# A change to a kernel

A Trainium2 kernel in raw Bass. Each change is traced through the code before it is run; then its result is given, and at the end why.

## The inputs

From the reference program:

~~~python
kernel_name = 'mk_sandwich_d1_jaxref_r2_46a774'
_drawn_inputs = setup_inputs
def setup_inputs(seed: int=0):
    np.random.seed(seed)
    _w = jnp.asarray
    def _L0_attn_setup():
        import jax, jax.numpy as jnp
        import numpy as np
        from jax import lax
        B, T, D, H = (4, 2048, 512, 16)
        d = D // H
        key = jax.random.key(seed)
        k0, k1, k2, k3, k4 = jax.random.split(key, 5)
        s = 1.0 / np.sqrt(D)
        x = jax.random.normal(k0, (B, T, D), dtype=jnp.float32)
        Wv = jax.random.normal(k1, (D, D), dtype=jnp.float32) * s
        Wo = jax.random.normal(k2, (D, D), dtype=jnp.float32) * s
        Wg = jax.random.normal(k3, (H, D), dtype=jnp.float32) * s
        Wb = jax.random.normal(k4, (H, D), dtype=jnp.float32) * s
        return {'x': x, 'Wv': Wv, 'Wo': Wo, 'Wg': Wg, 'Wb': Wb}
    _L0_attn_in = _L0_attn_setup()
    def _L0_ffn_setup():
        import jax, jax.numpy as jnp
        import numpy as np
        LN_EPS = 0.001
        EPS = 1e-05
        QB = 128.0
        def ste_round(x):
            return x + jax.lax.stop_gradient(jnp.round(x) - x)
        key = jax.random.key(seed)
        k1, k2 = jax.random.split(key)
        x = jax.random.normal(k1, (4, 4096, 512), dtype=jnp.float32)
        weight = jax.random.normal(k2, (512, 512), dtype=jnp.float32) * 0.02
        ln_gamma = jnp.ones((512,), dtype=jnp.float32)
        ln_beta = jnp.zeros((512,), dtype=jnp.float32)
        return {'x': x, 'weight': weight, 'ln_gamma': ln_gamma, 'ln_beta': ln_beta}
    _L0_ffn_in = _L0_ffn_setup()
    _d = {'L0_attn_x': _L0_attn_in['x'], 'L0_attn_Wv': _L0_attn_in['Wv'], 'L0_attn_Wo': _L0_attn_in['Wo'], 'L0_attn_Wg': _L0_attn_in['Wg'], 'L0_attn_Wb': _L0_attn_in['Wb'], 'L0_ffn_weight': _L0_ffn_in['weight'], 'L0_ffn_ln_gamma': _L0_ffn_in['ln_gamma'], 'L0_ffn_ln_beta': _L0_ffn_in['ln_beta']}
    _x0 = _d['L0_attn_x']
    _d['L0_attn_x'] = jax.random.normal(jax.random.fold_in(jax.random.key(seed), 1), (4, 4096, 512), dtype=_x0.dtype)
    del _x0
    return _d
def setup_inputs(seed=0):
    import zlib
    import numpy as np
    out = dict(_drawn_inputs(seed))
    spreads = {'L0_ffn_ln_gamma': (1.0, 0.2), 'L0_ffn_ln_beta': (0.0, 0.1)}
    factors = {}
    for name, (base, spread) in spreads.items():
        noise = np.random.default_rng([zlib.crc32(name.encode()), seed]).standard_normal(out[name].shape)
        drawn = base * np.exp(spread * noise) if base else spread * noise
        out[name] = jnp.asarray(drawn.astype(out[name].dtype))
    for name, factor in factors.items():
        out[name] = (out[name] * factor).astype(out[name].dtype)
    return out
~~~

## The kernel

This version passes the check below. Parts that the changes do not touch are left out, as marked.

~~~python
from contextlib import ExitStack
import concourse.bass as bass
from concourse import mybir
ALU = mybir.AluOpType
ACT = mybir.ActivationFunctionType
AX_X = mybir.AxisListType.X
F32 = mybir.dt.float32
F16 = mybir.dt.float16
I32 = mybir.dt.int32
RMAX = bass.bass_isa.ReduceOp.max
RADD = bass.bass_isa.ReduceOp.add
P = 128
B, T, D, H = 4, 4096, 512, 16
HD = D // H
C = P // B
KB = D // P
HB = P // HD
NT = T // C
BODY = 8
# ... lines 20 to 25 left out
G = 4
NG = NT // G
PARTS3 = ((0, 0), (0, 1), (1, 0))
def setup(nc, io, k):
    with ExitStack() as ctx:
# ... lines 31 to 56 left out
        banks = [ctx.enter_context(nc.psum_tensor(f"sbank{i}", [P, D], F32)) for i in range(2)]
# ... lines 58 to 110 left out
        def _(pe):
            pe.wait_ge(ident_s, 2)
            for n, (name, kb) in enumerate(turns):
# ... lines 114 to 117 left out
                for ob in range(KB):
                    last = pe.transpose(banks[n % 2][:, P * ob:P * ob + P],
# ... lines 120 to 123 left out
            for kb in range(KB):
                last = pe.transpose(banks[0][:, 2 * H * kb:2 * H * kb + 2 * H],
# ... lines 126 to 130 left out
        def _(act):
            act.wait_ge(scale_s, 4)
            for n, (name, kb) in enumerate(turns):
                act.wait_ge(turned, n + 1)
                c = names.index(name)
                nc.scalar.activation(wt[name][:, kb, :], banks[n % 2][:, :], ACT.Identity,
                                     scale=down[:, c:c + 1]).then_inc(scaled, 1)
            act.wait_ge(turned, len(turns) + 1)
            nc.scalar.activation(wt_g[:, :, :].rearrange("p k n -> p (k n)"), banks[0][:, 0:KB * 2 * H], ACT.Identity,
                                 scale=down[:, 2:3]).then_inc(scaled, 1)
# ... lines 141 to 205 left out
LAG_STATS = 12
LAG_VAR = 11
LAG_XHAT = 10
LAG_TURN = 9
LAG_NORM = 8
LAG_V = 7
LAG_GRAM = 6
LAG_KEYS = 1
LAG_PART = -1
LAG_OUT = -2
LAG_Y = -3
LAG_RES = -4
LAG_STATS2 = -5
LAG_Z = -6
LAG_MAX = -7
FIRST, LAST = -LAG_LOAD, NT - 1 - LAG_MAX
def attention(nc, io, k):
    with ExitStack() as ctx:
# ... lines 224 to 229 left out
        x_in = sb("x_in", [P, 4, D])
        x_res = sb("x_res", [P, 2, D])
        ln_sum = sb("ln_sum", [P, 2])
        ln_mean = sb("ln_mean", [P, 4, 2])
        ln_var = sb("ln_var", [P, 2])
        ln_sc = sb("ln_sc", [P, 2, 4])
        unread = {(n, m): sb(f"unread_{n}_{m}", [P, D]) for n, m in (("ln", "sum"), ("ln", "var"))}
        x_hat = sb("x_hat", [P, 4, D])
        x_part = sb("x_part", [P, 2, 2, D], F16)
        x_sq = sb("x_sq", [P, 2, D])
        xt = sb("xt", [P, 4, 2, KB, P], F16)
# ... lines 241 to 246 left out
        val = sb("val", [P, 8, D])
# ... lines 248 to 251 left out
        key = sb("key", [P, 2, D])
# ... lines 253 to 257 left out
        b_mask = sb("b_mask", [P, C, H])
        gram = sb("gram", [P, C, H])
        m_t = sb("m_t", [P, C, 2, H])
# ... lines 261 to 263 left out
        err = sb("err", [P, 2, D])
        state = sb("state", [P, 2, D])
        pred = sb("pred", [P, D])
        o_g = sb("o_g", [P, D])
        o_part = sb("o_part", [P, 2, 2, D], F16)
        ot = sb("ot", [P, 2, 2, KB, P], F16)
        y_var = sb("y_var", [P, 2])
        y_sc = sb("y_sc", [P, 2, 4])
        x1 = sb("x1", [P, 4, D])
        z_sum = sb("z_sum", [P, 2])
        z_mean = sb("z_mean", [P, 4, 2])
        z_var = sb("z_var", [P, 2])
        z_veps = sb("z_veps", [P, 2])
        ps_elim = [bank(f"ps_elim{i}") for i in range(2)]
        ps_zn, ps_v = bank("ps_zn"), bank("ps_v")
        ps_gram, ps_chain, ps_s, ps_y = bank("ps_gram"), bank("ps_chain"), bank("ps_s"), bank("ps_y")
        ps_xt = ps_gram[:, :].bitcast(F16)
        ps_ot = ps_gram
        ps_g = ps_v
        MULT = 2 * P
        x_loaded = [sem(f"x_loaded{i}") for i in range(4)]
# ... lines 285 to 306 left out
        def on(base, step, lag):
            n = times(base, BODY, step + lag)
            return n, (step + lag) % BODY, not isinstance(n, int) or 0 <= n < NT
        def upto(count):
            return min(count, NT) if isinstance(count, int) else count
        def times(base, many, more):
            return more if base is None else base * many + more
        def wait(eng, semaphore, count):
            if not isinstance(count, int) or count > 0:
                eng.wait_ge(semaphore, count)
        def quads(base, step, lag):
            return times(base, BODY // 4, (step + lag) // 4)
# ... lines 319 to 336 left out
        def _(sp):
            def step(base, j):
# ... lines 339 to 346 left out
                if live:
# ... lines 348 to 350 left out
                    sp.dma_start(gate[0:P:C, l, :], gates[C - 1:P:C, (l - 1) % 8, H:2 * H]).then_inc(gate_done[l], 16)
                n, l, live = on(base, j, LAG_GRAM)
                if live:
                    wait(sp, s["gates_done"], n + 1)
                    sp.dma_start(gate[1:P, l, :], gates[0:P - 1, l, H:2 * H]).then_inc(s["gate_moved"], 16)
                n, l, live = on(base, j, LAG_KEYS)
                if live:
# ... lines 358 to 360 left out
                    wait(sp, s["turned_psum"], n)
# ... lines 362 to 364 left out
                n, l, live = on(base, j, LAG_V)
                if live:
                    if isinstance(n, int) and n == 0:
                        sp.wait_ge(s["kbd_zero"], 1)
                    wait(sp, s["kt_done"], n + 1)
# ... lines 370 to 373 left out
                if live:
                    wait(sp, s["x1_done"], n - 1)
                    sp.dma_start(tile(x_res, l % 2), rows(io["x"], base, j, LAG_Y)).then_inc(res_loaded[l % 2], 16)
                n, l, live = on(base, j, LAG_STATS2)
                if live:
                    wait(sp, s["x1_done"], n + 1)
                    sp.dma_start(k["x1_dram"][bass.ds(n, 1), :, :].rearrange("a p d -> (a p) d"),
                                 x1[:, l % 4, :]).then_inc(x1_stored[l % 4], 16)
# ... lines 382 to 385 left out
        def _(pool):
            pool.memset(state[:, 0, :], 0.0).then_inc(s["state_done"], 1)
            pool.memset(key_bd[:, :, :, :], 0.0).then_inc(s["keybd_zero"], 1)
            pool.memset(kbd[:, :, :, :, :], 0.0).then_inc(s["kbd_zero"], 1)
            pool.memset(gates[:, BODY - 1, :], 0.0).then_inc(s["first_gate"], 1)
            def step(base, j):
                n, l, live = on(base, j, LAG_XHAT)
                if live:
                    wait(pool, s["ln_var"], n + 1)
                    wait(pool, s["sq_done"], n - 1)
                    sc = ln_sc[:, l % 2, :]
                    pool.tensor_tensor(sc[:, 2:3], ln_var[:, l % 2:l % 2 + 1], k["ln_eps"][:, :], ALU.add).then_inc(s["ln_veps"], 1)
                    wait(pool, s["ln_veps"], n + 1)
                    pool.tensor_tensor(sc[:, 0:1], sc[:, 2:3], k["neg_half"][:, :], ALU.pow).then_inc(s["ln_rstd"], 1)
                    wait(pool, s["ln_rstd"], n + 1)
                    pool.tensor_tensor(sc[:, 1:2], ln_mean[:, l % 4, 0:1], sc[:, 0:1], ALU.mult).then_inc(s["ln_scale"], 1)
                n, l, live = on(base, j, LAG_STATS2)
                if live:
                    wait(pool, s["x1_done"], n + 1)
                    wait(pool, s["z_var"], n - 3)
                    pool.tensor_tensor(z_mean[:, l % 4, :], z_sum[:, l % 2:l % 2 + 1].to_broadcast([P, 2]), k["mean_scales"][:, :],
                                       ALU.mult).then_inc(s["z_mean"], 1)
                n, l, live = on(base, j, LAG_V)
                if live:
                    wait(pool, s["rn_done"], n + 1)
                    wait(pool, s["keyt_done"], n - 1)
                    wait(pool, s["kt_psum"], n - 1)
                    wait(pool, s["keyb_done"], n - 1)
                    pool.tensor_tensor(heads(key[:, l % 2, :]), heads(x_hat[:, l % 4, :]), spread(rn[:, l % 2, :]),
                                       ALU.mult).then_inc(s["key_done"], 1)
                n, l, live = on(base, j, LAG_GRAM)
                if live:
                    wait(pool, s["gates_done"], n + 1)
                    wait(pool, s["mt_done"], n)
                    wait(pool, s["s_psum"], n - 7)
                    beta = gates[:, l, 0:H]
                    pool.tensor_tensor(b_mask[:, :, :], beta.unsqueeze(1).to_broadcast([P, C, H]),
                                       k["neg_mask"][:, :].unsqueeze(2).to_broadcast([P, C, H]), ALU.mult).then_inc(s["bmask_done"], 1)
                    pool.tensor_tensor(heads(key_b[:, l, :]), heads(key[:, l % 2, :]), spread(beta),
                                       ALU.mult).then_inc(s["keyb_done"], 1)
                n, l, live = on(base, j, LAG_STATS)
                if live:
                    wait(pool, s["ln_sums"], n + 1)
                    wait(pool, s["ln_var"], n - 3)
                    pool.tensor_tensor(ln_mean[:, l % 4, :], ln_sum[:, l % 2:l % 2 + 1].to_broadcast([P, 2]), k["mean_scales"][:, :],
                                       ALU.mult).then_inc(s["ln_mean"], 1)
                n, l, live = on(base, j, LAG_RES)
                if live:
                    wait(pool, s["y_var"], n + 1)
                    wait(pool, s["x1_done"], n - 1)
                    sc = y_sc[:, l % 2, :]
# ... lines 437 to 449 stand in the diff
                    wait(pool, s["z_done"], n - 1)
                    kept = k["z_scale"][:, 2 * n:2 * n + 2]
                    pool.tensor_scalar(z_veps[:, l % 2:l % 2 + 1], z_var[:, l % 2:l % 2 + 1], 1.0 + FFN_LN_EPS, LN_EPS * FFN_LN_EPS,
                                       ALU.mult, ALU.add).then_inc(s["z_veps"], 1)
                    wait(pool, s["z_veps"], n + 1)
# ... lines 455 to 460 stand in the diff
                    wait(pool, s["rn0_done"], n + 1)
                    pool.tensor_tensor(t[:, 0, :], y, y, ALU.mult).then_inc(s["rn_sq"], 1)
                    wait(pool, s["rn_sq"], n + 1)
                    pool.tensor_tensor(t[:, 1, :], t[:, 0, :], ss[:, l % 2, :], ALU.mult).then_inc(s["rn_half"], 1)
                    wait(pool, s["rn_half"], n + 1)
                    pool.tensor_scalar(t[:, 2, :], t[:, 1, :], -0.5, 1.5, ALU.mult, ALU.add).then_inc(s["rn_three"], 1)
# ... lines 467 to 490 stand in the diff
                    wait(pool, gate_done[l], eights(base, j, 0) * 16 + 16)
                    pool.tensor_tensor(heads(o_g[:, :]), heads(pred[:, :]), spread(gate[:, l, :]),
                                       ALU.mult).then_inc(s["o_done"], 1)
            run(step)
# ... lines 495 to 500 stand in the diff
                    wait(act, s["ln_sums"], n)
                    wait(act, s["z_var"], upto(j - 1 + LAG_STATS2 + 1))
# ... lines 503 to 526 stand in the diff
                    wait(act, s["ln_sums"], upto(j + LAG_STATS + 1))
                    wait(act, s["z_mean"], n + 1)
                    wait(act, s["z_veps"], n - 1)
                    nc.scalar.activation(unread["ln", "sum"][:, :], x1[:, l % 4, :], ACT.Square, scale=D ** -0.5, bias=z_mean[:, l % 4, 1:2],
                                         accum_out=z_var[:, l % 2:l % 2 + 1]).then_inc(s["z_var"], 1)
                n, l, live = on(base, j, LAG_VAR)
                if live:
                    wait(act, s["ln_var"], n)
                    wait(act, s["y_var"], upto(j + LAG_RES + 1))
                    wait(act, s["ln_mean"], n + 1)
                    wait(act, s["ln_veps"], n - 1)
                    nc.scalar.activation(unread["ln", "var"][:, :], x_in[:, l % 4, :], ACT.Square, scale=D ** -0.5, bias=ln_mean[:, l % 4, 1:2],
                                         accum_out=ln_var[:, l % 2:l % 2 + 1]).then_inc(s["ln_var"], 1)
                n, l, live = on(base, j, LAG_XHAT)
                if live:
                    wait(act, s["ln_scale"], n + 1)
                    act.wait_ge(x_loaded[l % 4], quads(base, j, LAG_XHAT) * 16 + 16)
                    wait(act, s["xlo_done"], n - 3)
                    wait(act, s["key_done"], n - 3)
# ... lines 546 to 551 stand in the diff
                    wait(act, s["ss_sum"], n - 1)
                    nc.scalar.activation(x_sq[:, l % 2, :], x_in[:, l % 4, :], ACT.Square,
                                         scale=sc[:, 0:1], bias=sc[:, 1:2]).then_inc(s["sq_done"], 1)
                n, l, live = on(base, j, 0)
                if live:
                    wait(act, s["err_psum"], n + 1)
# ... lines 558 to 574 stand in the diff
                    wait(act, s["g_psum"], n - 3)
# ... lines 576 to 592 stand in the diff
                    wait(act, s["rn0_done"], n)
                    nc.scalar.activation(ss_ln[:, :], ss[:, l % 2, :], ACT.Ln, scale=float(2 ** LN_SHIFT)).then_inc(s["ln_done"], 1)
                    wait(act, s["ln_done"], n + 1)
# ... lines 596 to 607 stand in the diff
                    wait(act, s["gden_done"], n - 1)
                    nc.scalar.activation(g_exp[:, l % 2, :], ps_g[:, 0:2 * H], ACT.Exp,
                                         scale=k["gate_unit"][:, 0:1]).then_inc(s["gexp_done"], 1)
# ... lines 611 to 625 stand in the diff
        def _(dve):
            def pair(base, j, ahead):
                q = j // 2 + ahead
                return times(base, BODY // 2, q), base is not None or 0 <= q < NT // 2, q % 2, times(base, BODY // 4, q // 2)
            def systems(base, j):
                q, live, r, _ = pair(base, j, 2)
                if live and j % 2 == 0:
                    wait(dve, s["mt_done"], q * 2 + 2)
                    wait(dve, s["tt_done"], q - 1)
                    dve.transpose(sys[:, r, :, :], m_t[:, :, :, :].rearrange("p i a h -> p i (a h)")).then_inc(s["sys_done"], 1)
            def diagonal(base, j):
                q, live, r, _ = pair(base, j, 2)
                if live and j % 2 == 0:
                    dve.wait_ge(s["sys_done"], q + 1)
                    flat = sys[:, r, :, :].rearrange("p i k -> p (i k)")
                    dve.memset(flat[:, 0:C * C:C + 1], 1.0).then_inc(s["diag_done"], 1)
            def columns(j):
                return (1, 8) if j % 2 == 0 else (8, HALF)
            def factors(r, c, lo, hi):
                return ps_elim[r][:, MULT:MULT + (C - 1 - lo) * (hi - lo)].rearrange("p (i k) -> p i k", k=hi - lo)
            def multipliers(base, j):
                lo, hi = columns(j)
                for (q, live, r, before), lo, hi in ((pair(base, j, 1), lo + HALF - 1, hi + HALF - 1), (pair(base, j, 2), lo, hi)):
# ... lines 649 to 655 left out
            def solve(base, j, part):
                lo, hi = columns(j)
                mine = range(lo + (hi - lo) * part // 3, lo + (hi - lo) * (part + 1) // 3)
                for c in mine:
                    old = (pair(base, j, 1), c + HALF - 1, lo + HALF - 1, hi + HALF - 1)
                    young = (pair(base, j, 2), c, lo, hi)
                    for (q, live, r, before), c, first, end in (old, young):
# ... lines 663 to 671 left out
                        dve.tensor_tensor(tmp, factors(r, c, first, end)[:, c - first:C - 1 - first, c - first:c - first + 1].to_broadcast(shape),
                                          sys[:, r, c:c + 1, 0:c].to_broadcast(shape), ALU.mult).then_inc(elim_prod[r], 1)
# ... lines 674 to 680 left out
            def solved(base, j):
                q, live, r, before = pair(base, j, 1)
                if live and j % 2 == 1:
                    dve.wait_ge(elim_done[r], before * (C - 2) + (C - 2))
                    wait(dve, s["err_psum"], q * 2 - 2)
                    dve.transpose(t_t[:, r, :, :, :].rearrange("p i a h -> p i (a h)"), sys[:, r, :, :]).then_inc(s["tt_done"], 1)
            dve.memset(k["z_ends"][:, 0, :], -3.0e38).then_inc(s["max_done"], 1)
            dve.memset(k["z_ends"][:, 1, :], 3.0e38).then_inc(s["min_done"], 1)
            def step(base, j):
# ... lines 690 to 698 left out
                if live:
                    wait(dve, s["pred_psum"], n + 1)
                    wait(dve, s["v_done"], n + 1)
                    wait(dve, s["err_psum"], n)
                    dve.tensor_tensor(rhs[:, :], val[:, l, :], ps_chain[:, :], ALU.subtract).then_inc(s["rhs_done"], 1)
# ... lines 704 to 709 left out
                n, l, live = on(base, j, LAG_RES)
                if live:
                    wait(dve, s["z_done"], n - 3)
                    if not isinstance(n, int) or n >= 4:
                        dve.wait_ge(x1_stored[l % 4], quads(base, j, LAG_RES) * 16)
# ... lines 715 to 717 left out
                    dve.scalar_tensor_tensor(out=x1[:, l % 4, :], in0=ps_y[:, :], scalar=y_sc[:, l % 2, 0:1], in1=x_res[:, l % 2, :],
                                             op0=ALU.mult, op1=ALU.add, accum_out=z_sum[:, l % 2:l % 2 + 1]).then_inc(s["x1_done"], 1)
                solve(base, j, 1)
                n, l, live = on(base, j, LAG_MAX)
                if live:
                    wait(dve, s["z_done"], n + 1)
                    dve.wait_ge(s["max_done"], n + 1)
                    dve.tensor_tensor(k["z_ends"][:, 0, :], ps_zn[:, :], k["z_ends"][:, 0, :], ALU.max).then_inc(s["max_done"], 1)
                    dve.wait_ge(s["min_done"], n + 1)
                    dve.tensor_tensor(k["z_ends"][:, 1, :], ps_zn[:, :], k["z_ends"][:, 1, :], ALU.min).then_inc(s["min_done"], 1)
                n, l, live = on(base, j, LAG_V)
                if live:
                    wait(dve, s["key_done"], n + 1)
                    wait(dve, s["pred_psum"], n - 7)
                    wait(dve, s["gram_psum"], n - 7)
                    dve.transpose(key_t[:, l, :, :], heads(key[:, l % 2, :])).then_inc(s["keyt_done"], 1)
                solve(base, j, 2)
                n, l, live = on(base, j, LAG_V)
                if live:
                    wait(dve, s["gden_done"], n + 1)
                    wait(dve, gate_done[(l + 1) % 8], eights(base, j, LAG_V + 1) * 16)
                    wait(dve, s["keyb_done"], n - 7)
                    wait(dve, s["o_done"], n - 7)
# ... lines 741 to 744 left out
        def _(pe):
            def blocks(half):
                for h in range(half * H // 2, (half + 1) * H // 2):
                    for b in range(B):
                        yield h, slice(C * b, C * b + C), slice(HD * h, HD * h + HD)
            def chain_ready(base, j):
                n, l, live = on(base, j, 0)
                if live:
                    wait(pe, s["err_done"], n)
                    wait(pe, s["state_done"], n + 1)
                    pe.wait_ge(keybd_loaded[n % 2], 16 * B * (n // 2 + 1))
            def error_ready(base, j):
                n, l, live = on(base, j, 0)
                if live:
                    wait(pe, s["tt_done"], times(base, BODY // 2, j // 2 + 1))
                    wait(pe, s["rhs_done"], n + 1)
            def gram_ready(base, j):
                n, l, live = on(base, j, LAG_GRAM)
                if live:
                    wait(pe, s["ot_done"], upto(j - 1 + LAG_OUT + 1))
                    wait(pe, s["xt_done"], upto(times(base, BODY, j + LAG_TURN)))
                    wait(pe, kbd_loaded[l % 2], halves(base, j, LAG_GRAM) * (16 * HB) + 16 * HB)
            def update_ready(base, j):
                n, l, live = on(base, j, 0)
                if live:
                    wait(pe, s["keyb_done"], n + 1)
                    wait(pe, s["err_done"], n + 1)
            def project(out, lhs, weights, steps):
                for i in steps:
                    kb, (a, w) = i // 3, PARTS3[i % 3]
                    last = pe.matmul(out, lhs[:, a, kb, :], weights[:, w, kb, :], start=(i == 0), stop=(i == 3 * KB - 1))
                return last
            WHOLE = 3 * KB
            SHARE = WHOLE // 4
            def step(base, j):
                n, l, live = on(base, j, 0)
                v, v_l, v_live = on(base, j, LAG_V)
                m, m_l, m_live = on(base, j, LAG_GRAM)
                def value(first, end):
                    if v_live:
                        return project(ps_v[:, :], xt[:, v_l % 4], k["wv"], range(first, end))
                def predict():
                    if live:
                        for g in range(KB):
                            for i in range(HB):
                                h = HB * g + i
                                out = ps_chain[HD * i:HD * i + HD, P * g:P * g + P]
                                last = pe.matmul(out, state[:, l % 2, HD * h:HD * h + HD], key_bd[:, :, h, :], start=True, stop=True)
                        last.then_inc(s["turned_psum"], 1)
                def turn_back():
                    if live:
                        wait(pe, s["turned_done"], n + 1)
                        for g in range(KB):
                            last = pe.transpose(ps_chain[:, P * g:P * g + P], rhs[:, P * g:P * g + P], k["ident"][:, :])
                        last.then_inc(s["pred_psum"], 1)
                def solve_error(half):
                    if live:
                        for h, q, e in blocks(half):
                            last = pe.matmul(ps_chain[q, e], t_t[q, l // 2 % 2, :, l % 2, h], rhs[q, e], start=True, stop=True)
                        return last
# ... lines 805 to 811 stand in the diff
                            q = slice(C * b, C * b + C)
# ... lines 813 to 832 stand in the diff
                    wait(pe, s["ot_done"], upto(j - 1 + LAG_OUT + 1))
                    if not on(base, j, LAG_GRAM)[2]:
                        wait(pe, s["xt_done"], n)
                    wait(pe, s["xlo_done"], n + 1)
                    for a in range(2):
                        for kb in range(KB):
# ... lines 839 to 844 stand in the diff
                    if y_live:
                        return project(ps_y[:, :], ot[:, y_l % 2], k["wo"], range(first, end))
                def update(half):
                    if live:
                        for h, q, e in blocks(half):
# ... lines 850 to 870 stand in the diff
                    wait(pe, s["xt_done"], upto(j + LAG_TURN + 1))
                    wait(pe, s["gram_done"], upto(j + LAG_GRAM + 1))
                    wait(pe, s["olo_done"], n + 1)
                    for a in range(2):
                        for kb in range(KB):
# ... lines 876 to 890 stand in the diff
FLAG_T = 2
FLAG_CLIP = 1
FBODY = 8
def feed_forward(nc, io, k):
    with ExitStack() as ctx:
        def sb(name, shape, dt=F32):
            return ctx.enter_context(nc.sbuf_tensor(name, shape, dt))
        def sem(name):
            return ctx.enter_context(nc.semaphore(name))
        top = sb("f_top", [P, 1])
        ends_g = sb("f_ends_g", [P, 2, D])
        ends = sb("f_ends", [P, 2, D])
        top_all = sb("f_top_all", [P, 1])
        topmost = sb("f_topmost", [1, 1])
        ones = sb("f_ones", [1, P])
        inv = sb("f_inv", [P, 1])
        q_scale = sb("q_scale", [P, 1])
        gb = sb("f_gb", [P, 2 * KB])
        unit = sb("f_unit", [P, 1])
        down = sb("f_down", [P, 1])
        y_eps = sb("y_eps", [P, 1])
        unit_t = sb("f_unit_t", [P, 1])
        x1 = sb("f_x1", [P, FBODY, G, D])
# ... lines 914 to 916 left out
        xq = sb("f_xq", [P, 2, 2, KB, G * P], F16)
        unread = sb("f_unread", [P, D])
        y_var = sb("f_y_var", [P, 2 * G])
        y_veps = sb("f_y_veps", [P, 2 * G])
        y_rstd = sb("f_y_rstd", [P, 2 * G])
        res = sb("f_res", [P, 2, G, D])
        ps_z = [ctx.enter_context(nc.psum_tensor(f"ps_z{i}", [P, G * P], F32)) for i in range(KB)]
        ps_f = [ctx.enter_context(nc.psum_tensor(f"ps_f{i}", [P, D], F32)) for i in range(G)]
# ... lines 925 to 932 left out
        def on(step, lag):
            g = step + lag
            return g, g % FBODY, 0 <= g < NG
        def wait(eng, semaphore, count):
            if count > 0:
                eng.wait_ge(semaphore, count)
        block = ctx.enter_context(nc.Block())
        @block.sync
        def _(sp):
            def step(j):
                g, r, live = on(j, FLAG_LOAD)
                if live:
                    wait(sp, s["f_res"], (g - (FBODY - 1)) * G)
                    sp.dma_start(x1[:, r, :, :], k["x1_dram"][g * G:g * G + G, :, :].rearrange("g p d -> p g d"))\
# ... lines 947 to 957 left out
        def _(pool):
            pool.wait_ge(s["f_unit"], 3)
            def rstd(j, lag, i):
                g, r, live = on(j, lag)
                if live:
# ... lines 963 to 965 left out
                    pool.tensor_tensor(y_veps[:, m:m + 1], y_var[:, m:m + 1], y_eps[:, 0:1], ALU.add).then_inc(s["f_veps"], 1)
                    pool.wait_ge(s["f_veps"], n + 1)
                    wait(pool, s["f_res"], n - 2 * G + 1)
                    pool.tensor_tensor(y_rstd[:, m:m + 1], y_veps[:, m:m + 1], k["neg_half"][:, 0:1],
# ... lines 970 to 975 left out
        def _(act):
            act.wait_ge(s["f_gb"], 1)
            def inputs(j, lag, blocks):
                g, r, live = on(j, lag)
                for kb in blocks if live else ():
# ... lines 981 to 983 left out
                    nc.scalar.activation(u[:, kb, :], ps_z[kb][:, :], ACT.Identity, scale=gb[:, kb:kb + 1],
                                         bias=gb[:, KB + kb:KB + kb + 1]).then_inc(s["f_u"], 1)
            def squares(j, lag, i):
                g, r, live = on(j, lag)
                if live:
# ... lines 989 to 992 left out
                    nc.scalar.activation(unread[:, :], ps_f[i][:, :], ACT.Square, scale=D ** -0.5,
                                         accum_out=y_var[:, m:m + 1]).then_inc(s["f_var"], 1)
# ... lines 995 to 1010 left out
        def _(dve):
# ... lines 1012 to 1038 left out
            def output(j, lag, i):
                g, r, live = on(j, lag)
                if live:
                    n, m = g * G + i, (g * G + i) % (2 * G)
                    if i == 0 and g >= 2:
                        dve.wait_ge(stored[r % 2], (g - r % 2) * (8 * B))
                    dve.wait_ge(s["f_rstd"], n + 1)
                    dve.scalar_tensor_tensor(out=res[:, r % 2, i, :], in0=ps_f[i][:, :], scalar=y_rstd[:, m:m + 1], in1=x1[:, r, i, :],
                                             op0=ALU.mult, op1=ALU.add).then_inc(s["f_res"], 1)
            def norm(j, tiles):
                g, r, live = on(j, FLAG_Z)
                for i in tiles if live else ():
# ... lines 1051 to 1053 left out
                    sc = k["z_scale"][:, (g * G + i) * 2:(g * G + i) * 2 + 2]
# ... lines 1055 to 1075 left out
        def _(pe):
# ... lines 1077 to 1081 left out
            def turn(j, kb):
                g, r, live = on(j, FLAG_T)
                if live:
# ... lines 1085 to 1087 left out
                    for i in range(G):
                        last = pe.transpose(ps_z[kb][:, P * i:P * i + P], z[:, r % 2, i, P * kb:P * kb + P], k["ident"][:, :])
                    last.then_inc(s["f_zt"], 1)
            def step(j):
                g, r, live = on(j, 0)
                for i in range(G):
                    if live:
# ... lines 1095 to 1097 left out
                        for m in range(2 * KB):
                            kb, a = m // 2, m % 2
                            last = pe.matmul(ps_f[i][:, :], xq[:, r % 2, a, kb, P * i:P * i + P], k["wq"][:, kb, :],
# ... lines 1101 to 1104 left out
def build(nc, x, Wv, Wo, Wg, Wb, Wf, gamma, beta, out):
    io = dict(x=x, Wv=Wv, Wo=Wo, Wg=Wg, Wb=Wb, Wf=Wf, gamma=gamma, beta=beta, out=out)
    with ExitStack() as ctx:
        def sb(name, shape, dt=F32):
            return ctx.enter_context(nc.sbuf_tensor(name, shape, dt))
        k = dict(
            ident=sb("ident", [P, P]), ident_half=sb("ident_half", [P, P], F16), neg_mask=sb("neg_mask", [P, C]), neg_half=sb("neg_half", [P, 1]),
# ... lines 1112 to 1114 left out
            wgb=sb("wgb", [P, 2, KB, 2 * H], F16), wq=sb("wq", [P, KB, D], F16),
            w_mean=sb("w_mean", [P, 1]), attn_eps=sb("attn_eps", [P, 1]), gate_unit=sb("gate_unit", [P, 1]),
            gamma_bc=sb("gamma_bc", [P, D]), beta_bc=sb("beta_bc", [P, D]), gb_cols=sb("gb_cols", [P, 2 * KB]),
            z_scale=sb("z_scale", [P, 2 * NT]),
# ... lines 1119 to 1140 left out
~~~

## The check

Each version is built for the chip and then run in the instruction-level simulator with its race detector on. The run must end, and the outputs must be finite and agree with the reference within bounds. A version can fail by a data race, a semaphore race, a deadlock, NaN or inf, wrong values, a read of memory that it has not written, or a refusal by the build. The simulator fills memory that was never written with NaN and refuses most reads of bytes that still belong to an earlier tile.

## Change 1, to the kernel above

~~~diff
--- before.py
+++ after.py
@@ -437,13 +437,6 @@
                     pool.tensor_tensor(sc[:, 2:3], y_var[:, l % 2:l % 2 + 1], k["attn_eps"][:, :], ALU.add).then_inc(s["y_veps"], 1)
                     wait(pool, s["y_veps"], n + 1)
                     pool.tensor_tensor(sc[:, 0:1], sc[:, 2:3], k["neg_half"][:, :], ALU.pow).then_inc(s["y_rstd"], 1)
-                n, l, live = on(base, j, LAG_XHAT)
-                if live:
-                    wait(pool, s["xhat_done"], n + 1)
-                    wait(pool, s["xhi_done"], n + 1)
-                    wait(pool, s["xt_psum"], n - 1)
-                    pool.tensor_tensor(x_part[:, l % 2, 1, :], x_hat[:, l % 4, :], x_part[:, l % 2, 0, :],
-                                       ALU.subtract).then_inc(s["xlo_done"], 1)
                 n, l, live = on(base, j, LAG_Z)
                 if live:
                     wait(pool, s["z_var"], n + 1)
@@ -455,6 +448,31 @@
                     pool.tensor_tensor(kept[:, 0:1], z_veps[:, l % 2:l % 2 + 1], k["neg_half"][:, :], ALU.pow).then_inc(s["z_rstd"], 1)
                     wait(pool, s["z_rstd"], n + 1)
                     pool.tensor_tensor(kept[:, 1:2], z_mean[:, l % 4, 0:1], kept[:, 0:1], ALU.mult).then_inc(s["z_scale"], 1)
+                n, l, live = on(base, j, LAG_XHAT)
+                if live:
+                    wait(pool, s["xhat_done"], n + 1)
+                    wait(pool, s["xhi_done"], n + 1)
+                    wait(pool, s["xt_psum"], n - 1)
+                    pool.tensor_tensor(x_part[:, l % 2, 1, :], x_hat[:, l % 4, :], x_part[:, l % 2, 0, :],
+                                       ALU.subtract).then_inc(s["xlo_done"], 1)
+                n, l, live = on(base, j, LAG_GRAM)
+                if live:
+                    wait(pool, s["gram_done"], n + 1)
+                    wait(pool, s["bmask_done"], n + 1)
+                    wait(pool, s["sys_done"], times(base, BODY // 2, (j + LAG_GRAM) // 2))
+                    pool.tensor_tensor(m_t[:, :, l % 2, :], gram[:, :, :], b_mask[:, :, :], ALU.mult).then_inc(s["mt_done"], 1)
+                n, l, live = on(base, j, 0)
+                if live:
+                    wait(pool, s["err_done"], n + 1)
+                    wait(pool, s["v_done"], n + 1)
+                    wait(pool, s["o_done"], n)
+                    pool.tensor_tensor(pred[:, :], val[:, l, :], err[:, l % 2, :], ALU.subtract).then_inc(s["pred_done"], 1)
+                n, l, live = on(base, j, LAG_PART)
+                if live:
+                    wait(pool, s["ohi_done"], n + 1)
+                    wait(pool, s["ot_psum"], n - 1)
+                    pool.tensor_tensor(o_part[:, l % 2, 1, :], o_g[:, :], o_part[:, l % 2, 0, :],
+                                       ALU.subtract).then_inc(s["olo_done"], 1)
                 n, l, live = on(base, j, LAG_NORM)
                 if live:
                     y, t = rn0[:, l % 2, :], rn_t[:, :, :]
@@ -467,24 +485,8 @@
                     wait(pool, s["rn_three"], n + 1)
                     wait(pool, s["key_done"], n - 1)
                     pool.tensor_tensor(rn[:, l % 2, :], t[:, 2, :], y, ALU.mult).then_inc(s["rn_done"], 1)
-                n, l, live = on(base, j, LAG_PART)
-                if live:
-                    wait(pool, s["ohi_done"], n + 1)
-                    wait(pool, s["ot_psum"], n - 1)
-                    pool.tensor_tensor(o_part[:, l % 2, 1, :], o_g[:, :], o_part[:, l % 2, 0, :],
-                                       ALU.subtract).then_inc(s["olo_done"], 1)
-                n, l, live = on(base, j, LAG_GRAM)
-                if live:
-                    wait(pool, s["gram_done"], n + 1)
-                    wait(pool, s["bmask_done"], n + 1)
-                    wait(pool, s["sys_done"], times(base, BODY // 2, (j + LAG_GRAM) // 2))
-                    pool.tensor_tensor(m_t[:, :, l % 2, :], gram[:, :, :], b_mask[:, :, :], ALU.mult).then_inc(s["mt_done"], 1)
                 n, l, live = on(base, j, 0)
                 if live:
-                    wait(pool, s["err_done"], n + 1)
-                    wait(pool, s["v_done"], n + 1)
-                    wait(pool, s["o_done"], n)
-                    pool.tensor_tensor(pred[:, :], val[:, l, :], err[:, l % 2, :], ALU.subtract).then_inc(s["pred_done"], 1)
                     wait(pool, s["pred_done"], n + 1)
                     wait(pool, s["ohi_done"], n)
                     wait(pool, s["olo_done"], n)
@@ -495,6 +497,19 @@
         @block.scalar
         def _(act):
             def step(base, j):
+                n, l, live = on(base, j, 0)
+                if live:
+                    wait(act, s["turned_psum"], n + 1)
+                    wait(act, s["err_psum"], n)
+                    nc.scalar.activation(rhs[:, :], ps_chain[:, :], ACT.Copy).then_inc(s["turned_done"], 1)
+                n, l, live = on(base, j, LAG_RES)
+                if live:
+                    wait(act, s["y_psum"], n + 1)
+                    wait(act, s["y_var"], n)
+                    wait(act, s["ln_var"], upto(j - 1 + LAG_VAR + 1))
+                    wait(act, s["y_veps"], n - 1)
+                    nc.scalar.activation(unread["ln", "var"][:, :], ps_y[:, :], ACT.Square, scale=D ** -0.5,
+                                         accum_out=y_var[:, l % 2:l % 2 + 1]).then_inc(s["y_var"], 1)
                 n, l, live = on(base, j, LAG_STATS)
                 if live:
                     act.wait_ge(x_loaded[l % 4], quads(base, j, LAG_STATS) * 16 + 16)
@@ -503,24 +518,6 @@
                     wait(act, s["ln_mean"], n - 1)
                     nc.scalar.activation(unread["ln", "sum"][:, :], x_in[:, l % 4, :], ACT.Copy,
                                          accum_out=ln_sum[:, l % 2:l % 2 + 1]).then_inc(s["ln_sums"], 1)
-                n, l, live = on(base, j, 0)
-                if live:
-                    wait(act, s["turned_psum"], n + 1)
-                    wait(act, s["err_psum"], n)
-                    nc.scalar.activation(rhs[:, :], ps_chain[:, :], ACT.Copy).then_inc(s["turned_done"], 1)
-                n, l, live = on(base, j, LAG_RES)
-                if live:
-                    wait(act, s["y_psum"], n + 1)
-                    wait(act, s["y_var"], n)
-                    wait(act, s["ln_var"], upto(j - 1 + LAG_VAR + 1))
-                    wait(act, s["y_veps"], n - 1)
-                    nc.scalar.activation(unread["ln", "var"][:, :], ps_y[:, :], ACT.Square, scale=D ** -0.5,
-                                         accum_out=y_var[:, l % 2:l % 2 + 1]).then_inc(s["y_var"], 1)
-                n, l, live = on(base, j, LAG_GRAM)
-                if live:
-                    wait(act, s["gram_psum"], n + 1)
-                    wait(act, s["mt_done"], n)
-                    nc.scalar.activation(gram[:, :, :].rearrange("p i h -> p (i h)"), ps_gram[:, :], ACT.Copy).then_inc(s["gram_done"], 1)
                 n, l, live = on(base, j, LAG_STATS2)
                 if live:
                     wait(act, s["z_var"], n)
@@ -546,6 +543,20 @@
                     sc = ln_sc[:, l % 2, :]
                     nc.scalar.activation(x_hat[:, l % 4, :], x_in[:, l % 4, :], ACT.Identity,
                                          scale=sc[:, 0:1], bias=sc[:, 1:2]).then_inc(s["xhat_done"], 1)
+                n, l, live = on(base, j, LAG_V)
+                if live:
+                    wait(act, s["v_psum"], n + 1)
+                    wait(act, s["o_done"], n - 7)
+                    wait(act, s["rhs_done"], n - 7)
+                    nc.scalar.activation(val[:, l, :], ps_v[:, :], ACT.Copy).then_inc(s["v_done"], 1)
+                n, l, live = on(base, j, LAG_GRAM)
+                if live:
+                    wait(act, s["gram_psum"], n + 1)
+                    wait(act, s["mt_done"], n)
+                    nc.scalar.activation(gram[:, :, :].rearrange("p i h -> p (i h)"), ps_gram[:, :], ACT.Copy).then_inc(s["gram_done"], 1)
+                n, l, live = on(base, j, LAG_XHAT)
+                if live:
+                    sc = ln_sc[:, l % 2, :]
                     wait(act, s["xt_psum"], n - 1)
                     nc.scalar.activation(x_part[:, l % 2, 0, :], x_in[:, l % 4, :], ACT.Identity,
                                          scale=sc[:, 0:1], bias=sc[:, 1:2]).then_inc(s["xhi_done"], 1)
@@ -558,17 +569,6 @@
                     wait(act, s["s_psum"], n - 1)
                     wait(act, s["pred_done"], n - 1)
                     nc.scalar.activation(err[:, l % 2, :], ps_chain[:, :], ACT.Copy).then_inc(s["err_done"], 1)
-                n, l, live = on(base, j, LAG_PART)
-                if live:
-                    wait(act, s["o_done"], n + 1)
-                    wait(act, s["ot_psum"], n - 1)
-                    nc.scalar.activation(o_part[:, l % 2, 0, :], o_g[:, :], ACT.Copy).then_inc(s["ohi_done"], 1)
-                n, l, live = on(base, j, LAG_V)
-                if live:
-                    wait(act, s["v_psum"], n + 1)
-                    wait(act, s["o_done"], n - 7)
-                    wait(act, s["rhs_done"], n - 7)
-                    nc.scalar.activation(val[:, l, :], ps_v[:, :], ACT.Copy).then_inc(s["v_done"], 1)
                 n, l, live = on(base, j, LAG_TURN)
                 if live:
                     wait(act, s["xt_psum"], n + 1)
@@ -576,17 +576,17 @@
                     last, most, src = later(l)
                     nc.scalar.activation(last, src[:, :, 0:1], ACT.Copy)
                     nc.scalar.activation(most, src[:, :, 1:C], ACT.Copy).then_inc(s["xt_done"], 1)
-                n, l, live = on(base, j, 0)
-                if live:
-                    wait(act, s["s_psum"], n + 1)
-                    wait(act, s["pred_psum"], n)
-                    nc.scalar.activation(state[:, (l + 1) % 2, :], ps_s[:, :], ACT.Copy).then_inc(s["state_done"], 1)
                 n, l, live = on(base, j, LAG_V)
                 if live:
                     wait(act, s["kt_psum"], n + 1)
                     wait(act, s["gram_psum"], n - 1)
                     nc.scalar.activation(kt[:, l % 2, :, :].rearrange("p k t -> p (k t)"), ps_v[:, :],
                                          ACT.Copy).then_inc(s["kt_done"], 1)
+                n, l, live = on(base, j, LAG_PART)
+                if live:
+                    wait(act, s["o_done"], n + 1)
+                    wait(act, s["ot_psum"], n - 1)
+                    nc.scalar.activation(o_part[:, l % 2, 0, :], o_g[:, :], ACT.Copy).then_inc(s["ohi_done"], 1)
                 n, l, live = on(base, j, LAG_NORM)
                 if live:
                     wait(act, s["ss_done"], n + 1)
@@ -596,12 +596,20 @@
                     wait(act, s["rn_done"], n - 1)
                     nc.scalar.activation(rn0[:, l % 2, :], ss_ln[:, :], ACT.Exp, scale=-0.5,
                                          bias=k["rn_bias"][:, 0:1]).then_inc(s["rn0_done"], 1)
-                n, l, live = on(base, j, LAG_OUT)
-                if live:
-                    wait(act, s["ot_psum"], n + 1)
-                    wait(act, s["y_psum"], n - 1)
-                    nc.scalar.activation(ot[:, l % 2, :, :, :].rearrange("p a k t -> p (a k t)"), ps_ot[:, :].bitcast(F16),
-                                         ACT.Copy).then_inc(s["ot_done"], 1)
+                n, l, live = on(base, j, 0)
+                if live:
+                    wait(act, s["s_psum"], n + 1)
+                    wait(act, s["pred_psum"], n)
+                    nc.scalar.activation(state[:, (l + 1) % 2, :], ps_s[:, :], ACT.Copy).then_inc(s["state_done"], 1)
+                n, l, live = on(base, j, LAG_Z)
+                if live:
+                    wait(act, s["z_scale"], n + 1)
+                    wait(act, s["max_done"], n + 1)
+                    wait(act, s["min_done"], n + 1)
+                    wait(act, s["x1_done"], n + 1)
+                    sc = k["z_scale"][:, 2 * n:2 * n + 2]
+                    nc.scalar.activation(ps_zn[:, :], x1[:, l % 4, :], ACT.Identity,
+                                         scale=sc[:, 0:1], bias=sc[:, 1:2]).then_inc(s["z_done"], 1)
                 n, l, live = on(base, j, LAG_V)
                 if live:
                     wait(act, s["g_psum"], n + 1)
@@ -611,15 +619,12 @@
                     wait(act, s["gexp_done"], n + 1)
                     wait(act, s["gates_done"], n)
                     nc.scalar.activation(g_den[:, :], g_exp[:, l % 2, :], ACT.Identity, bias=k["one"][:, 0:1]).then_inc(s["gden_done"], 1)
-                n, l, live = on(base, j, LAG_Z)
-                if live:
-                    wait(act, s["z_scale"], n + 1)
-                    wait(act, s["max_done"], n + 1)
-                    wait(act, s["min_done"], n + 1)
-                    wait(act, s["x1_done"], n + 1)
-                    sc = k["z_scale"][:, 2 * n:2 * n + 2]
-                    nc.scalar.activation(ps_zn[:, :], x1[:, l % 4, :], ACT.Identity,
-                                         scale=sc[:, 0:1], bias=sc[:, 1:2]).then_inc(s["z_done"], 1)
+                n, l, live = on(base, j, LAG_OUT)
+                if live:
+                    wait(act, s["ot_psum"], n + 1)
+                    wait(act, s["y_psum"], n - 1)
+                    nc.scalar.activation(ot[:, l % 2, :, :, :].rearrange("p a k t -> p (a k t)"), ps_ot[:, :].bitcast(F16),
+                                         ACT.Copy).then_inc(s["ot_done"], 1)
             nc.scalar.preload_act_table_set("natural_log_exp_and_others")
             run(step)
         @block.vector
@@ -805,7 +810,16 @@
                 if live and not on(base, j - 1, LAG_Y)[2]:
                     chain_ready(base, j)
                 predict()
+                if v_live:
+                    wait(pe, s["gexp_done"], v)
+                    wait(pe, s["xt_done"], upto(v + 2))
+                value(0, SHARE + 1)
+                turn_back()
+                last = value(SHARE + 1, WHOLE)
+                if v_live:
+                    last.then_inc(s["v_psum"], 1)
                 gram_ready(base, j)
+                error_ready(base, j)
                 if m_live:
                     for g in range(KB):
                         for b in range(B):
@@ -813,20 +827,10 @@
                             out = ps_gram[q, :].rearrange("p (i h) -> p h i", h=H)[:, HB * g:HB * g + HB, :]
                             last = pe.matmul(out, kt[:, m_l % 2, g, q], kbd[:, m_l % 2, :, g, q], start=True, stop=True)
                     last.then_inc(s["gram_psum"], 1)
-                if v_live:
-                    wait(pe, s["gexp_done"], v)
-                    wait(pe, s["xt_done"], upto(v + 2))
-                turn_back()
-                value(0, 2 * SHARE)
-                error_ready(base, j)
-                value(2 * SHARE, 2 * SHARE + 1)
                 solve_error(0)
                 last = solve_error(1)
                 if live:
                     last.then_inc(s["err_psum"], 1)
-                last = value(2 * SHARE + 1, WHOLE)
-                if v_live:
-                    last.then_inc(s["v_psum"], 1)
                 n, l, live = on(base, j, LAG_TURN)
                 if live:
                     wait(pe, s["gram_done"], upto(times(base, BODY, j + LAG_GRAM + 1)))
@@ -839,6 +843,12 @@
                             last = pe.transpose(ps_xt[:, D * a + P * kb:D * a + P * kb + P], x_part[:, l % 2, a, P * kb:P * kb + P],
                                                 k["ident_half"][:, :])
                     last.then_inc(s["xt_psum"], 1)
+                if v_live:
+                    wait(pe, s["key_done"], v + 1)
+                    wait(pe, s["v_done"], v + 1)
+                    for kb in range(KB):
+                        last = pe.transpose(ps_v[:, P * kb:P * kb + P], key[:, v_l % 2, P * kb:P * kb + P], k["ident"][:, :])
+                    last.then_inc(s["kt_psum"], 1)
                 y, y_l, y_live = on(base, j, LAG_Y)
                 n, l, live = on(base, j, 0)
                 def output(first, end):
@@ -850,21 +860,23 @@
                             last = pe.matmul(ps_s[q, e], key_b[q, l, e], err[q, l % 2, e],
                                              start=(isinstance(n, int) and n == 0 and h == 0), stop=True, skip_group_check=True)
                         return last
-                update_ready(base, j)
-                update(0)
-                last = update(1)
-                if live:
-                    last.then_inc(s["s_psum"], 1)
-                if v_live:
-                    wait(pe, s["key_done"], v + 1)
-                    wait(pe, s["v_done"], v + 1)
-                    for kb in range(KB):
-                        last = pe.transpose(ps_v[:, P * kb:P * kb + P], key[:, v_l % 2, P * kb:P * kb + P], k["ident"][:, :])
-                    last.then_inc(s["kt_psum"], 1)
                 if y_live:
                     wait(pe, s["x1_done"], y)
                     wait(pe, s["ot_done"], y + 1)
-                output(0, 2 * SHARE)
+                output(0, SHARE + 1)
+                update_ready(base, j)
+                output(SHARE + 1, SHARE + 2)
+                update(0)
+                last = update(1)
+                if live:
+                    last.then_inc(s["s_psum"], 1)
+                output(SHARE + 2, 2 * SHARE + 2)
+                if v_live:
+                    wait(pe, s["kt_done"], v + 1)
+                    project(ps_g[:, 0:2 * H], xt[:, v_l % 4], k["wgb"], range(WHOLE)).then_inc(s["g_psum"], 1)
+                last = output(2 * SHARE + 2, WHOLE)
+                if y_live:
+                    last.then_inc(s["y_psum"], 1)
                 n, l, live = on(base, j, LAG_OUT)
                 if live:
                     wait(pe, s["ot_done"], n)
@@ -876,15 +888,8 @@
                             last = pe.transpose(ps_ot[:, :].bitcast(F16)[:, D * a + P * kb:D * a + P * kb + P],
                                                 o_part[:, l % 2, a, P * kb:P * kb + P], k["ident_half"][:, :])
                     last.then_inc(s["ot_psum"], 1)
-                if v_live:
-                    wait(pe, s["kt_done"], v + 1)
-                    project(ps_g[:, 0:2 * H], xt[:, v_l % 4], k["wgb"], range(WHOLE)).then_inc(s["g_psum"], 1)
-                output(2 * SHARE, WHOLE - 1)
                 if y_live:
                     chain_ready(base, j + 1)
-                last = output(WHOLE - 1, WHOLE)
-                if y_live:
-                    last.then_inc(s["y_psum"], 1)
             run(step)
 FLAG_LOAD = 5
 FLAG_Z = 3
~~~

### Trace

1. Hunks in order.
- Pool: `xlo_done` moves below the Z block. mt (`m_t`, `mt_done`) and `pred` move ahead of PART and NORM. PART moves ahead of NORM. The `o_done` product stays last.
- Act: the `rhs` copy and RES square move ahead of STATS. `val` and `gram` copies move between `x_hat` and `xhi_done`. PART moves below the `kt` copy, `state` below NORM, Z before the gate exp, OUT to the end.
- PE: the value projection (`ps_v`) moves ahead of gram and brackets `turn_back`, and `error_ready` precedes the gram matmuls. The key transpose moves before the update. The output projection brackets the update and g projection, and OUT transposes follow `y_psum`.
- No buffer, shape, slot count or semaphore target changes.

2. Completeness of the moves. Every removed block reappears with its waits: PART keeps `ohi_done n+1`, `ot_psum n-1`; `state` keeps `s_psum n+1`, `pred_psum n`; Z keeps `z_scale`, `max_done`, `min_done`, `x1_done`. XHAT in Act is split, and its second half redefines `sc = ln_sc[:, l % 2, :]` after a fresh `on(base, j, LAG_XHAT)`, so `l` is not left over from GRAM. The next block, sq, keeps that `l`.

3. Projection ranges. SHARE is 3 and WHOLE 12. Value runs 0..3, then 4..11: start at i=0, stop at i=11, increment on the last. Output runs 0..3, 4, 5..7, 8..11. Nothing is missed or repeated. Between the value parts PE writes `ps_chain`; between the output parts it writes `ps_s` and `ps_v`. Does another start clear open has_written bits? The PSUM page of the Trainium skill confines that clear to one bank's quadrants, and these are separate banks. The accumulations survive.

4. Bank `ps_v`, middle trip j=20. Value is tile 27 and waits `gexp_done` 27, so tile 26's gate logits have been read. `xt_done` upto(29) is tile 28, turned at step 19. Act copies `ps_v` after `v_psum` 28. The key transpose waits `v_done` 28, g waits `kt_done` 28, and gexp waits `g_psum`. PE writes and Act reads alternate strictly, so there is no collision.

5. Bank `ps_gram`, j=20. `gram_ready` waits `ot_done` upto(18), tile 17 from step 19, and `xt_done` 29, tile 28 from step 19. Gram 26 is written. TURN of tile 29 waits `gram_done` 27. OUT of tile 18 waits `xt_done` upto(30) and `gram_done` 27. Could OUT, now after output, meet a reader? Those two waits and `ot_done` 18 cover all three kinds of reader.

6. Bank `ps_chain`, j=20. Predict follows `err_done` 20, through chain_ready called at the end of step 19. Act copies on `turned_psum` 21; turn_back waits `turned_done` 21. DVE subtracts on `pred_psum` 21; solve_error waits `rhs_done` 21; Act reads on `err_psum` 21. Moving chain_ready after `y_psum` still leaves it before the next predict. For j=0..3, where the previous Y is not live, the call at the top of step covers it.

7. `ps_y`: output of tile 17 waits `x1_done` 17, tile 16's last reader. That tile's `y_var` square precedes it through `y_rstd`. `ps_s`: state 19's read finished before predict 20 (`state_done` 21), so update 20 may write.

8. SBUF slots. `x_part` slot of tile 30 was read by the tile 28 transpose; both writers wait `xt_psum` 29. `val` slot 27%8 was tile 19's; `o_done` 20 and `rhs_done` 20 cover both readers. `ot` slot of tile 18 was tile 16's, and `y_psum` 17 covers it. `o_g`: the product waits `ohi_done` 20 and `olo_done` 20, and olo of tile 19 now sits above it. `pred` waits `o_done` 20. `err` slot of tile 20 waits `s_psum` 19 and `pred_done` 19. `state` slot of tile 21 waits `pred_psum` 20. `kt` slot of tile 27 waits `gram_psum` 26. `m_t` waits the previous pair's `sys_done`.

9. The unread scratch pair. RES waits `ln_var` upto(31), VAR of step 19; VAR then waits `y_var` upto(17), RES of step 20. STATS waits `z_var` upto(15), STATS2 of step 19, and STATS2 waits `ln_sums` upto(33). Order matches placement: RES before VAR, STATS before STATS2.

10. Deadlock, Act against PE, step 20. Act: rhs (predict), RES (`y_psum` 17, step 19), STATS, STATS2, VAR, `x_hat`, val (`v_psum` 28, after turn_back, which needs only the first Act block), gram (`gram_psum` 27). That gram now sits behind error_ready: `tt_done` 11 comes from DVE's `solved` at step 19; `rhs_done` 21 needs `pred_psum` 21, `v_done` 21 (step 13) and `err_psum` 20. No circle. Then xhi, err, and TURN copy: `xt_psum` 30 needs `xlo_done` 30, Pool's step 19, plus the gram copy above. The kt copy needs `key_done` 28, early in Pool. PART needs `o_done` 20, step 19.

11. Later Act blocks. NORM waits `ss_done` 29; its DVE lines are left out. It preceded the gate exp before and still does. State now stands behind it: does DVE need state 20 before ss? No visible DVE wait of step 20 ahead of ss needs it. State needs `s_psum` 21, which now also needs output's `x1_done` 17. That comes from DVE RES at step 20 after Pool's `y_rstd`, which needs `y_var` 17, Act's second block. Pool before it needs only `ln_sums` 33 from Act's third block and older results. Closed.

12. Z (tile 14) waits `max_done` 15: initial 1 plus tiles 0..13, so DVE MAX of step 20. That waits `z_done` 14, step 19, and stands after RES. Gate exp needs `g_psum` 28, issued after the update and `kt_done` 28, without needing Z. OUT copy needs `ot_psum` 19, whose `olo_done` 19 is Pool's step 19. DVE's gates wait on `gden_done` 28 is behind MAX and key_t, so it cannot starve Z.

13. Pool, step 20. xlo waits xhi; mt waits `gram_done` 27, already ahead of xhi, and `sys_done` 13, DVE's systems at step 20. The call's position is left out, but its waits are `mt_done` 26 (step 19) and `tt_done`. No visible DVE wait of step 20 needs pred, olo, rn or o of step 20: `key_done` 28 uses rn 27 from step 19, and gates use `o_done` 20. Pred waits `err_done` 21, olo waits ohi; Act reaches both without later Pool work. NORM last is needed first at step 21's key.

14. SP: kbd waits `kt_done` 28, then the residual load waits an old `x1_done`; PE's step 20 needs kbd and residual from step 19. keybd for tile 21 waits `turned_psum` 21 and comes before kbd.

15. Ends. At j=-8 tile 1 is turned, waiting `xlo_done` 2 from j=-9. At j=-7 value 0 waits `xt_done` 2, satisfied. Negative counts are skipped. After tile NT-1, upto caps counts at NT and the live guards keep `last` from being used when None. With GRAM dead, TURN's own branch waits `xt_done`; drain steps for OUT wait capped counts already reached.

16. Weighing. Every relocated block keeps its guards, and the cross-engine orders form no circle in the visible lines. The riskiest new access is the early value write into `ps_v`, closed by `wait(pe, s["gexp_done"], v)`; the riskiest wait is output's `x1_done` ahead of the update, closed by step 11. Remaining doubt is in left-out DVE placements. The forecast is a pass.

Verdict before the run: it passes the check (chance of passing: 88 in 100).

### Result

The version passed the check. It also gave the right result on a Trainium2 chip.

## Why change 1 passed

A near version deadlocked:

~~~text
DeadlockException: Deadlock detected!
simulate(): machine quiescent with 14 timeline(s) still parked — deadlock:
  Core 0: ACT waits for PE, PE waits for DVE, DVE waits for PL, PL waits for ACT.
  Core 0: ACT is stuck at I-12069 (EventSemaphore, just before kernel.py:595): s_psum (Sem204) is 4 and must be >= 5. PE I-35463 (Matmult, kernel.py:860) would add 1, but comes 70 instructions after I-35392, where PE is stuck; 123 more instructions would add to it.
  Core 0: PE is stuck at I-35392 (EventSemaphore, just before kernel.py:780): x1_done (Sem216) is 0 and must be >= 1
~~~

From that version to this one:

~~~diff
--- before.py
+++ after.py
@@ -511,4 +511,12 @@
                     nc.scalar.activation(unread["ln", "var"][:, :], ps_y[:, :], ACT.Square, scale=D ** -0.5,
                                          accum_out=y_var[:, l % 2:l % 2 + 1]).then_inc(s["y_var"], 1)
+                n, l, live = on(base, j, LAG_STATS)
+                if live:
+                    act.wait_ge(x_loaded[l % 4], quads(base, j, LAG_STATS) * 16 + 16)
+                    wait(act, s["ln_sums"], n)
+                    wait(act, s["z_var"], upto(j - 1 + LAG_STATS2 + 1))
+                    wait(act, s["ln_mean"], n - 1)
+                    nc.scalar.activation(unread["ln", "sum"][:, :], x_in[:, l % 4, :], ACT.Copy,
+                                         accum_out=ln_sum[:, l % 2:l % 2 + 1]).then_inc(s["ln_sums"], 1)
                 n, l, live = on(base, j, LAG_STATS2)
                 if live:
@@ -612,12 +620,4 @@
                     wait(act, s["gates_done"], n)
                     nc.scalar.activation(g_den[:, :], g_exp[:, l % 2, :], ACT.Identity, bias=k["one"][:, 0:1]).then_inc(s["gden_done"], 1)
-                n, l, live = on(base, j, LAG_STATS)
-                if live:
-                    act.wait_ge(x_loaded[l % 4], quads(base, j, LAG_STATS) * 16 + 16)
-                    wait(act, s["ln_sums"], n)
-                    wait(act, s["z_var"], upto(j - 1 + LAG_STATS2 + 1))
-                    wait(act, s["ln_mean"], n - 1)
-                    nc.scalar.activation(unread["ln", "sum"][:, :], x_in[:, l % 4, :], ACT.Copy,
-                                         accum_out=ln_sum[:, l % 2:l % 2 + 1]).then_inc(s["ln_sums"], 1)
                 n, l, live = on(base, j, LAG_OUT)
                 if live:
~~~

The new PE order makes `update` wait for residual work. `wait(pe, s["x1_done"], y)` now stands before `update(0)`, so `s_psum` needs the previous tile's `x1_done`. DVE writes `x1` with `y_sc`, which Pool makes in its RES block. Pool reaches RES only after its STATS block's `wait(pool, s["ln_sums"], n + 1)`. So Act must issue the STATS copy before its wait on `s_psum` for the state copy. Here that copy is Act's third block, ahead of STATS2 and far ahead of the state copy.

The near version had it after `g_den`, behind the state copy. Its message fits step 4:
- Act waits for `s_psum` 5 (state, tile 4).
- PE waits for `x1_done` 1 (output of tile 1) ahead of the update.
- DVE waits for Pool, likely on `y_rstd` of tile 0; that wait is among lines left out.
- Pool waits for Act, likely on `ln_sums` 17, tile 16.

Act's STATS copy of tile 16 stood behind the parked state wait, closing the circle. In the kernel before the change, `update` preceded the wait on `x1_done`, so `s_psum` did not depend on it, and Act's STATS came first. The rule comes from the code's in-order streams and the message: an increment standing behind a wait on the same engine cannot help to meet it.

The trace in hindsight. Step 11 decided it: it followed `s_psum` 21 to `x1_done` 17, `y_rstd` and "ln_sums 33 from Act's third block", the very chain that the near version broke.

False: step 13, "NORM last": in Pool the `o_done` product follows NORM. Step 14, "PE's step 20 needs kbd and residual from step 19": PE needs `kbd`, but `x_res` is read by DVE's `scalar_tensor_tensor`; PE meets it only through `x1_done`. Neither changes the result.

Steps 11, 12 and 13 leaned on left-out DVE lines (the `ss_done` producer, the wait on `y_rstd`, the place of `systems`). The pass in the simulator settles those doubts for deadlock, and the chip run gave the right result.

To carry over. When a reorder puts a new wait ahead of an increment on one engine, follow that wait through the other engines' in-order streams, and check that no increment it needs stands behind a wait on the delayed increment.
